# A change to a kernel

A Trainium2 kernel in raw Bass. Each change is traced through the code before it is run; then its result is given, and at the end why.

## The inputs

From the reference program:

~~~python
kernel_name = 'mk_seq_postln_d1_jaxref_r8_d5901f'
_drawn_inputs = setup_inputs
def setup_inputs(seed: int=0):
    np.random.seed(seed)
    _w = jnp.asarray
    def _L0_attn_setup():
        import jax, jax.numpy as jnp
        import numpy as np
        import math
        B, T, C = (2, 256, 256)
        NH, L = (16, 128)
        key = jax.random.key(seed)
        ks = jax.random.split(key, 7)
        s = 0.02
        return {'x': jax.random.normal(ks[0], (B, T, C), dtype=jnp.float32), 'W_lat': jax.random.normal(ks[1], (C, L), dtype=jnp.float32) * s, 'b_lat': jnp.zeros((L,), dtype=jnp.float32), 'W_d': jax.random.normal(ks[2], (C, NH * L), dtype=jnp.float32) * s, 'b_d': jnp.zeros((NH * L,), dtype=jnp.float32), 'W_proj': jax.random.normal(ks[3], (NH * L, C), dtype=jnp.float32) * s, 'b_proj': jnp.zeros((C,), dtype=jnp.float32)}
    _L0_attn_in = _L0_attn_setup()
    def _L0_ffn_setup():
        import jax, jax.numpy as jnp
        import numpy as np
        B, S, D, DFF = (4, 512, 256, 1024)
        CAPACITY_FACTOR = 0.5
        K = int(CAPACITY_FACTOR * S)
        key = jax.random.key(seed)
        ks = jax.random.split(key, 5)
        hidden_states = jax.random.normal(ks[0], (B, S, D), dtype=jnp.float32)
        router_weight = jax.random.normal(ks[1], (D,), dtype=jnp.float32) * 0.02
        router_bias = jnp.zeros((1,), dtype=jnp.float32)
        w1 = jax.random.normal(ks[2], (D, DFF), dtype=jnp.float32) * (1.0 / np.sqrt(D))
        b1 = jnp.zeros((DFF,), dtype=jnp.float32)
        w2 = jax.random.normal(ks[3], (DFF, D), dtype=jnp.float32) * (1.0 / np.sqrt(DFF))
        b2 = jnp.zeros((D,), dtype=jnp.float32)
        return {'hidden_states': hidden_states, 'router_weight': router_weight, 'router_bias': router_bias, 'w1': w1, 'b1': b1, 'w2': w2, 'b2': b2}
    _L0_ffn_in = _L0_ffn_setup()
    _d = {'L0_attn_x': _L0_attn_in['x'], 'L0_attn_W_lat': _L0_attn_in['W_lat'], 'L0_attn_b_lat': _L0_attn_in['b_lat'], 'L0_attn_W_d': _L0_attn_in['W_d'], 'L0_attn_b_d': _L0_attn_in['b_d'], 'L0_attn_W_proj': _L0_attn_in['W_proj'], 'L0_attn_b_proj': _L0_attn_in['b_proj'], 'L0_ffn_router_weight': _L0_ffn_in['router_weight'], 'L0_ffn_router_bias': _L0_ffn_in['router_bias'], 'L0_ffn_w1': _L0_ffn_in['w1'], 'L0_ffn_b1': _L0_ffn_in['b1'], 'L0_ffn_w2': _L0_ffn_in['w2'], 'L0_ffn_b2': _L0_ffn_in['b2']}
    _x0 = _d['L0_attn_x']
    _d['L0_attn_x'] = jax.random.normal(jax.random.fold_in(jax.random.key(seed), 1), (2, 512, 256), dtype=_x0.dtype)
    del _x0
    return _d
def setup_inputs(seed=0):
    import zlib
    import numpy as np
    out = dict(_drawn_inputs(seed))
    spreads = {'L0_attn_b_lat': (0.0, 0.1),
     'L0_attn_b_d': (0.0, 2.0),
     'L0_attn_b_proj': (0.0, 0.1),
     'L0_ffn_b1': (0.0, 0.596),
     'L0_ffn_b2': (0.0, 0.411)}
    factors = {'L0_attn_W_d': 6.639}
    for name, (base, spread) in spreads.items():
        noise = np.random.default_rng([zlib.crc32(name.encode()), seed]).standard_normal(out[name].shape)
        drawn = base * np.exp(spread * noise) if base else spread * noise
        out[name] = jnp.asarray(drawn.astype(out[name].dtype))
    for name, factor in factors.items():
        out[name] = (out[name] * factor).astype(out[name].dtype)
    return out
~~~

## The kernel

This version passes the check below. Parts that the changes do not touch are left out, as marked.

~~~python
import math
from contextlib import ExitStack
import concourse.bass as bass
from concourse import mybir
F32 = mybir.dt.float32
F32R = mybir.dt.float32r
BF16 = mybir.dt.bfloat16
ACT = mybir.ActivationFunctionType
ALU = mybir.AluOpType
AX_X = mybir.AxisListType.X
P = 128
BATCH, SEQ, DIM = 2, 512, 256
HEADS, LAT = 16, 128
FFN = 1024
KEEP = SEQ // 2
TILES = SEQ // P
CH = DIM // P
FCH = FFN // P
RCH = KEEP // P
# ... lines 20 to 28 left out
def mk_layer_kernel(nc, x, W_lat, b_lat, W_d, b_d, W_proj, b_proj, router_w, router_b,
                    w1, b1, w2, b2, out):
    with ExitStack() as top:
        def sb(name, shape, dt=F32, stack=top):
            return stack.enter_context(nc.sbuf_tensor(name, shape, dt))
        def sem(name):
            return top.enter_context(nc.semaphore(name))
        x1 = sb("x1", [P, BATCH * TILES, DIM])
        W2_AT = CH * FFN
# ... lines 38 to 46 stand in the diff
        iota_col = sb("iota_col", [P, RCH])
        B_LAT, B_ONE, BIASES = HEADS, HEADS + 1, HEADS + 1 + FCH
        bias_rows = sb("bias_rows", [BIASES, P])
        bias_cols = sb("bias_cols", [P, BIASES])
        bproj_all = sb("bproj_all", [P, DIM])
        b2_all = sb("b2_all", [P, DIM])
        rw_all = sb("rw_all", [P, DIM])
        rb_all = sb("rb_all", [P, 1])
        zero = sb("zero", [P, 512])
# ... lines 56 to 59 left out
        st = sb("st", [P, BATCH * 2, TILES, 6])
# ... lines 61 to 63 left out
        dots = sb("dots", [P, BATCH, TILES])
        score = sb("score", [P, BATCH, TILES])
        score_row = sb("score_row", [P, SEQ])
        beats = sb("beats", [P, TILES, SEQ], BF16)
        ties = sb("ties", [P, TILES, P], BF16)
# ... lines 69 to 75 stand in the diff
        sel = sb("sel", [P, BATCH * TILES, KEEP], F32R)
        selT = sb("selT", [P, BATCH, RCH, SEQ], F32R)
        bank = [top.enter_context(nc.psum_tensor(f"bank{i}", [P, 512], F32)) for i in range(6)]
        ps_s3, ps_s2, ps_s10, ps_t0, ps_t1, ps_qy = bank
# ... lines 80 to 88 stand in the diff
        kT_ready, kT_done, kT_hi_done, kT_first_done, kT_split = (
            sem(n) for n in ("kT_ready", "kT_done", "kT_hi_done", "kT_first_done", "kT_split"))
        k_turned, k_last_done, k_hi_done, k_split = (
            sem(n) for n in ("k_turned", "k_last_done", "k_hi_done", "k_split"))
        wd_hi_done, wd_split = sem("wd_hi_done"), sem("wd_split")
        wp_hi_done, wp_split = sem("wp_hi_done"), sem("wp_split")
        wf_hi_done, wf_split = sem("wf_hi_done"), sem("wf_split")
        q_ready, q_first_done, q_hi_done, q_lo_done = (
            sem(n) for n in ("q_ready", "q_first_done", "q_hi_done", "q_lo_done"))
        scores_ready, negmax_done, exp_done, rinv_done = (
            sem(n) for n in ("scores_ready", "negmax_done", "exp_done", "rinv_done"))
        norm_act, norm_dve = sem("norm_act"), sem("norm_dve")
        pt_ready, pt_last_done, pt_hi_done, pt_lo_done = (
            sem(n) for n in ("pt_ready", "pt_last_done", "pt_hi_done", "pt_lo_done"))
        y_ready, y_hi_done, y_lo_done = sem("y_ready"), sem("y_hi_done"), sem("y_lo_done")
        proj_done, proj_half, out_taken = sem("proj_done"), sem("proj_half"), sem("out_taken")
        stats_done, aggr_done, var_done, rstd_done, ln_done = (
            sems(n) for n in ("stats_done", "aggr_done", "var_done", "rstd_done", "ln_done"))
        dots_done, score_done, score_turned, score_row_done = (
            sems(n) for n in ("dots_done", "score_done", "score_turned", "score_row_done"))
        compared, rank_row_ready, rank_ready, rank_row_done, rank_done = (
            sems(n) for n in ("compared", "rank_row_ready", "rank_ready", "rank_row_done", "rank_done"))
        sel_done, selT_done, tanh_done, weight_done = (
            sems(n) for n in ("sel_done", "selT_done", "tanh_done", "weight_done"))
        x1_hi_done, x1_split, x1_doubled = sems("x1_hi_done"), sems("x1_split"), sems("x1_doubled")
        gathered, xs_hi_done, xs_split = sems("gathered"), sems("xs_hi_done"), sems("xs_split")
        hid_ready, gelu_done, hid_hi_done, hid_split = (
            sems(n) for n in ("hid_ready", "gelu_done", "hid_hi_done", "hid_split"))
        net_ready, net_hi_done, net_split = (
            sems(n) for n in ("net_ready", "net_hi_done", "net_split"))
        scattered, sum_done, stored = sems("scattered"), sems("sum_done"), sems("stored")
# ... lines 120 to 123 left out
        x_nat = sb("x_nat", [P, BATCH * TILES, DIM], F32, att)
        wlat_raw = sb("wlat_raw", [P, CH, LAT], F32, att)
        wlat_hi, wlat_lo = sb("wlat_hi", [P, CH, LAT], F32R, att), sb("wlat_lo", [P, CH, LAT], F32R, att)
# ... lines 127 to 156 left out
        net_lo = sb("net_lo", [P, BATCH, RCH, DIM], F32R)
        def p_tile(s, j):
            return probs[s][:, P_OFF[j]:P_OFF[j] + (j + 1) * P]
        score_bank = {3: ps_s3[:, :], 2: ps_s2[:, 0:3 * P], 1: ps_s10[:, 2 * P:4 * P], 0: ps_s10[:, 0:P]}
        turns = [([0], ps_t0, ps_t0[:, :], slice(PT_OFF[0], PT_OFF[0] + 4 * P)),
                 ([1], ps_t1, ps_t1[:, 0:3 * P], slice(PT_OFF[1], PT_OFF[1] + 3 * P)),
                 ([3, 2], ps_t0, ps_t0[:, P:3 * P], slice(PT_OFF[2], PT_OFF[2] + 2 * P))]
        class Period:
# ... lines 165 to 168 left out
            def batch(self, k):
                return (self.fixed + k) // HEADS
            def place(self, k):
                return (self.fixed + k) % 2
            def use(self, k):
                return self.turn + (self.fixed + k) // 2
            def head(self, k):
                return self.p + (k - self.batch(k) * HEADS)
        LOOPS = [(3, 5)]
        LAST = UNITS + 2
        def periods(eng, body):
            p = -1
            for first, times in LOOPS + [(LAST, 0)]:
                for q in range(p, first):
                    body(Period(q, q, 0))
                if times:
                    with eng.Fori(0, times) as i:
# ... lines 186 to 191 stand in the diff
        AT_SELECT = AT_RANK_ROW
        WF_PERIODS = [17, 18, 19, 20, 22, 23, 24, 25]
        WF_PART = WF_COLS // len(WF_PERIODS)
        def x1_of(b):
            return x1[:, b * TILES:(b + 1) * TILES, :]
        hidden_banks = [ps_s10, ps_s3, ps_s2, ps_qy]
        def hidden_bank(f):
            return hidden_banks[f % len(hidden_banks)][:, 0:KEEP]
        def net_bank(b, r):
            return ps_out[:, 2 * r + b, :]
        def chosen_bank(c):
            return (ps_s3, ps_s2)[c][:, 0:KEEP]
        ps_kT = ps_out[:, 0:2, :].rearrange("p a d -> p (a d)")
        ps_k = ps_out[:, 2:4, :].rearrange("p a d -> p (a d)")
        block = top.enter_context(nc.Block())
# ... lines 207 to 234 stand in the diff
                    sp.dma_start(wf_raw[:, 0:W2_AT].rearrange("p (c f) -> p c f", c=CH),
                                 w1.rearrange("(c p) f -> p c f", p=P)).then_inc(w1_in, 16)
# ... lines 237 to 249 stand in the diff
                (lh, ll), (rh, rl) = left, right
                pe.matmul(dst, lh, rh, start=first, stop=False, skip_group_check=check)
# ... lines 252 to 266 stand in the diff
                    pe.wait_ge(kT_done, b)
                for c in range(CH):
                    pe.wait_ge(x_split, CH * b + c + 1)
                    last = product(ps_kT, (wlat_hi[:, c, :], wlat_lo[:, c, :]),
                                   (xT_hi[b][:, c, :], xT_lo[b][:, c, :]), c == 0, c == CH - 1)
                last.then_inc(kT_ready, 1)
            def turn_k(b):
                pe.wait_ge(kT_done, b + 1)
                if b:
                    pe.wait_ge(k_split, b)
# ... lines 277 to 282 stand in the diff
            pe.transpose(ps_s2[:, 0:BIASES], bias_rows[:, :], ident[0:BIASES, 0:BIASES]).then_inc(bias_turned, 1)
            project_k(0)
            pe.wait_ge(wd_split, 1)
            for c in range(CH):
                last = product(ps_qy[:, :], (wd_hi[0][:, c, :], wd_lo[0][:, c, :]),
                               (xT_hi[0][:, c, :], xT_lo[0][:, c, :]), c == 0, c == CH - 1)
            last.then_inc(q_ready, 1)
            turn_k(0)
            turn_x(1)
            pe.wait_ge(consts, 2)
            pe.wait_ge(bias_done, 1)
            def scores(at, js):
                p, b, s = at.p, at.batch(0), at.place(0)
# ... lines 296 to 298 left out
                for j in js:
                    n = (j + 1) * P
                    dst = score_bank[j]
# ... lines 302 to 307 left out
                    if j:
                        product(dst, (qT_hi[s][:, t], qT_lo[s][:, t]), (kT_hi[b][:, 0:n], kT_lo[b][:, 0:n]), last=False)
                    else:
                        pe.matmul(dst, qT_first[s][:, :], kT_first[b][:, :], start=True, stop=False)
                    last = pe.matmul(dst[:, t], ident_bf[:, :], mask_bf[:, :], start=False, stop=True)
                    if j != 1:
                        last.then_inc(scores_ready, 1)
            def turn(at, n):
                p, s = at.p, at.place(-1)
                tiles, dst, _, _ = turns[n]
# ... lines 318 to 321 left out
                if n == 1 and at.fixed - 1 in (AT_TURN, AT_RANK_ROW, AT_RANK):
                    pe.wait_ge({AT_TURN: score_row_done, AT_RANK_ROW: rank_row_done, AT_RANK: rank_done}[at.fixed - 1][0], 1)
                if at.fixed == 1 and n < CH:
                    pe.wait_ge(x_split, CH + n + 1)
                a = 0
                for i in tiles:
                    for j in range(i, TILES):
                        last = pe.transpose(dst[:, a:a + P], p_tile(s, j)[:, i * P:(i + 1) * P], ident[:, :])
                        a += P
                last.then_inc(pt_ready, 1)
            def queries(at):
# ... lines 333 to 335 left out
                for c in range(CH):
                    last = product(ps_qy[:, :], (wd_hi[s][:, c, :], wd_lo[s][:, c, :]),
                                   (xT_hi[b][:, c, :], xT_lo[b][:, c, :]), c == 0, c == CH - 1)
                last.then_inc(q_ready, 1)
            def project(at):
                b, s = at.batch(-2), at.place(-2)
                head = at.fixed - 2 - b * HEADS
# ... lines 343 to 350 left out
                for j in range(TILES):
                    t = slice(j * P, (j + 1) * P)
                    last = product(ps_out[:, j, :], (yT_hi[:, t], yT_lo[:, t]), (wp_hi[s][:, :], wp_lo[s][:, :]),
                                   head == 0 and j % 2 == 0, head == HEADS - 1, True)
                    if j == 1 and at.fixed == LAST - 1:
                        last.then_inc(proj_half, 1)
                last.then_inc(proj_done, 1)
            def values(at):
                p, b = at.p, at.batch(-1)
# ... lines 360 to 363 left out
                for i in range(TILES - 1):
# ... lines 365 to 367 left out
                    product(ps_qy[:, SEQ - n:], (k_hi[b][:, i, :], k_lo[b][:, i, :]),
                            (pT_hi[:, t], pT_lo[:, t]), i == 0, False)
                wait(pe, pt_last_done, p)
                pe.matmul(ps_qy[:, SEQ - P:], k_last[b][:, :], pT_last[:, :], start=False, stop=True).then_inc(y_ready, 1)
            def turn_scores(b, dst):
                pe.wait_ge(score_done[b], 1)
                for j in range(TILES):
                    last = pe.transpose(dst[:, j * P:(j + 1) * P], score[:, b, j:j + 1].to_broadcast([P, P]), ident[:, :])
                last.then_inc(score_turned[b], 1)
            def rank_cols(b, dst):
                pe.wait_ge(compared[b], 3 * TILES - 1)
                for j in range(TILES):
                    for i in range(TILES):
                        pe.matmul(dst[:, j:j + 1], beats[:, i, j * P:(j + 1) * P], ones_bf[:, 0:1],
                                  start=(i == 0), stop=False)
# ... lines 383 to 393 stand in the diff
                pe.wait_ge(exp_done, 4 * UNITS)
                if b:
                    pe.wait_ge(xs_split[0], CH)
                    pe.wait_ge(gelu_done[0], FCH)
                for j in range(TILES):
                    pe.wait_ge(sel_done[b], j + 1)
                    for c in range(CH):
                        t, cs = b * TILES + j, slice(c * P, (c + 1) * P)
                        pe.matmul(chosen_bank(c), x1_hi[:, t, cs], sel[:, t, :], start=(j == 0), stop=False,
                                  skip_group_check=True)
                        last = pe.matmul(chosen_bank(c), x1_lo[:, t, cs], sel[:, t, :], start=False,
                                         stop=(j == TILES - 1), skip_group_check=True)
                        if j == TILES - 1:
                            last.then_inc(gathered[b], 1)
            def hidden(b, fs):
                for f in fs:
                    if f == 0:
                        pe.wait_ge(xs_split[b], CH)
                        pe.wait_ge(wf_split, len(WF_PERIODS))
                        if b:
                            pe.wait_ge(gelu_done[0], FCH)
# ... lines 415 to 418 left out
                    for c in range(CH):
                        w = slice(c * FFN + f * P, c * FFN + (f + 1) * P)
                        last = product(hidden_bank(f), (wf_hi[:, w], wf_lo[:, w]),
                                       (xs_hi[:, b, c, :], xs_lo[:, b, c, :]), c == 0, c == CH - 1)
                    last.then_inc(hid_ready[b], 1)
# ... lines 424 to 433 stand in the diff
                        pe.wait_ge(hid_split[b], f + 1)
                    w = slice(W2_AT + f * DIM, W2_AT + (f + 1) * DIM)
                    t = slice(r * P, (r + 1) * P)
                    last = product(net_bank(b, r), (hid_hi[:, b, f, t], hid_lo[:, b, f, t]),
                                   (wf_hi[:, w], wf_lo[:, w]), False, f == FCH - 1, True)
                    if f == FCH - 1:
                        last.then_inc(net_ready[b], 1)
            def scatter(b):
                pe.wait_ge(selT_done[b], RCH)
                if b == 0:
                    pe.wait_ge(rank_done[1], 1)
# ... lines 445 to 447 left out
                for q in range(RCH):
                    pe.wait_ge(net_split[b], q + 1)
                    for j in range(TILES):
                        dst = (ps_t0, ps_t1)[j // 2][:, (j % 2) * DIM:(j % 2 + 1) * DIM]
                        one = selT[:, b, q, j * P:(j + 1) * P]
                        pe.matmul(dst, one, net_hi[:, b, q, :], start=(q == 0 and j % 2 == 0), stop=False,
                                  skip_group_check=True)
                        last = pe.matmul(dst, one, net_lo[:, b, q, :], start=False, stop=(q == RCH - 1),
                                         skip_group_check=True)
                        if j % 2 and q == RCH - 1:
                            last.then_inc(scattered[b], 1)
# ... lines 459 to 508 left out
        def _(act):
# ... lines 510 to 517 left out
            def x_high(b):
                for c in range(CH):
                    act.wait_ge(x_turned, CH * b + c + 1)
                    act.copy(xT_hi[b][:, c, :], (ps_t0, ps_t1)[c][:, :]).then_inc(x_hi_done, 1)
# ... lines 522 to 524 left out
            def k_high(b):
                act.wait_ge(k_turned, b + 1)
                act.copy(k_last[b][:, :], ps_k[:, SEQ - P:]).then_inc(k_last_done, 1)
                act.copy(k_hi[b][:, :, :], ps_k[:, 0:SEQ - P].rearrange("p (j l) -> p j l", l=LAT)).then_inc(k_hi_done, 1)
# ... lines 529 to 540 left out
            def turned(at, n):
                wait(act, pt_ready, at.p * 3 - 2 + n)
                if n == 2:
                    act.copy(pT_last[:, :], ps_t0[:, 0:P]).then_inc(pt_last_done, 1)
                act.copy(pT_hi[:, turns[n][3]], turns[n][2]).then_inc(pt_hi_done, 1)
            def period(at):
# ... lines 547 to 566 left out
                if at.live(0):
                    wait(act, rinv_done, p * 2 + 1)
                    act.mul(p_tile(at.place(0), 3), p_tile(at.place(0), 3),
                            rinv[:, at.place(0), 3:4]).then_inc(norm_act, 1)
# ... lines 571 to 579 left out
                if at.fixed == UNITS - 1:
                    act.wait_ge(consts, CONSTS)
                    act.activation(gelu_first[:, :], zero[:, 0:1], ACT.Gelu_apprx_tanh)
                if at.fixed == UNITS:
                    chosen(0)
            def x1_high(b):
                for half in range(2):
                    t = slice(b * TILES + 2 * half, b * TILES + 2 * half + 2)
                    act.wait_ge(ln_done[b], 2 * half + 2)
                    act.copy(x1_hi[:, t, :], x1[:, t, :]).then_inc(x1_hi_done[b], 1)
            def row_of_scores(b, src):
# ... lines 591 to 593 left out
                act.copy(score_row[:, :], src[:, :]).then_inc(score_row_done[b], 1)
                act.activation(half_tanh[:, b, :], score[:, b, :], ACT.Tanh, bias=0.0, scale=0.5).then_inc(tanh_done[b], 1)
            def row_of_ranks(b, src):
                act.wait_ge(rank_row_ready[b], 1)
                if b:
                    act.wait_ge(selT_done[0], RCH)
                act.copy(rank_row[:, :], src[:, :]).then_inc(rank_row_done[b], 1)
            def col_of_ranks(b, src):
# ... lines 602 to 607 stand in the diff
                if b:
                    act.wait_ge(hid_split[0], f + 1)
                act.activation(hid[:, f, :], hidden_bank(f), ACT.Gelu_apprx_tanh,
                               bias=bias_cols[:, B_ONE + f:B_ONE + f + 1], scale=1.0).then_inc(gelu_done[b], 1)
            def hidden_high(b, f):
# ... lines 613 to 622 stand in the diff
                    act.wait_ge(gathered[b], c + 1)
                    act.copy(xs_hi[:, b, c, :], chosen_bank(c)).then_inc(xs_hi_done[b], 1)
            def net_high(b, r):
                act.wait_ge(net_ready[b], r + 1)
                act.copy(net_hi[:, b, r, :], net_bank(b, r)).then_inc(net_hi_done[b], 1)
            periods(act, period)
            hidden_layer(0)
            row_of_scores(1, ps_t0)
            x1_high(1)
            net_high(0, 0)
            col_of_ranks(1, ps_t0)
            row_of_ranks(1, ps_t1)
# ... lines 635 to 637 left out
            for r in range(RCH):
                net_high(1, r)
        @block.vector
        def _(dve):
            def queries_low(k, place, head):
# ... lines 643 to 648 stand in the diff
                                  xT_hi[b][:, c, :].bitcast(F32), ALU.subtract).then_inc(x_split, 1)
            def kT_bias(b):
                dve.wait_ge(kT_ready, b + 1)
                dve.tensor_scalar(kT[b][:, :], ps_kT, bias_cols[:, B_LAT:B_LAT + 1], None,
                                  ALU.add).then_inc(kT_done, 1)
            def kT_low(b):
                dve.wait_ge(kT_hi_done, b + 1)
                dve.wait_ge(kT_done, b + 1)
                dve.scalar_tensor_tensor(kT_lo[b][:, :], kT[b][:, :], SCALE, kT_hi[b][:, :].bitcast(F32),
                                         ALU.mult, ALU.subtract).then_inc(kT_split, 1)
                dve.tensor_scalar(kT_first[b][:, :], kT[b][:, 0:P], SCALE, None, ALU.mult).then_inc(kT_first_done, 1)
            def k_low(b):
# ... lines 661 to 666 stand in the diff
            dve.tensor_copy(bias_cols[:, :], ps_s2[:, 0:BIASES]).then_inc(bias_done, 1)
            dve.wait_ge(bias_done, 1)
            kT_bias(0)
            kT_low(0)
# ... lines 671 to 673 left out
            def start_x1(b):
                dve.wait_ge(rows_in, 64)
                dve.tensor_tensor(x1_of(b), x_nat[:, b * TILES:(b + 1) * TILES, :],
                                  bproj_all[:, :].unsqueeze(1).broadcast_to([P, TILES, DIM]),
                                  ALU.add).then_inc(x1_started, 1)
            def maxima(at, js):
                s = at.place(0)
# ... lines 681 to 685 left out
            def turned(at, n):
                wait(dve, pt_hi_done, at.p * 3 - 2 + n)
                _, _, src, dst = turns[n]
                dve.tensor_tensor(pT_lo[:, dst], src, pT_hi[:, dst].bitcast(F32), ALU.subtract).then_inc(pt_lo_done, 1)
            def inverse_sums(at, js, exps):
                s = at.place(0)
# ... lines 692 to 699 left out
            def period(at):
                p = at.p
                if at.live(-2):
                    wait(dve, y_hi_done, p - 1)
                    dve.tensor_tensor(yT_lo[:, :], ps_qy[:, :], yT_hi[:, :].bitcast(F32),
                                      ALU.subtract).then_inc(y_lo_done, 1)
# ... lines 706 to 756 left out
            def take_out(b, half):
# ... lines 758 to 760 left out
                dve.tensor_tensor(x1[:, t, :], ps_out[:, 2 * half:2 * half + 2, :], x1[:, t, :],
                                  ALU.add).then_inc(out_taken, 1)
            def layernorm_stats(b, which, half):
                k = which * BATCH + b
                tiles = range(2 * half, 2 * half + 2)
                if which == 0:
                    dve.wait_ge(out_taken, 2 * b + half + 1)
                for j in tiles:
                    if which:
                        dve.wait_ge(sum_done[b], j + 1)
                    dve.bn_stats(st[:, k, j, :], x1[:, b * TILES + j, :]).then_inc(stats_done[b], 1)
                for j in tiles:
                    dve.wait_ge(stats_done[b], which * TILES + j + 1)
                    dve.bn_aggr(mv[:, k, j, :], st[:, k, j, :]).then_inc(aggr_done[b], 1)
                dve.wait_ge(aggr_done[b], which * TILES + 2 * half + 2)
                t = slice(2 * half, 2 * half + 2)
                dve.tensor_scalar(ve[:, k, t], mv[:, k, t, 1], EPS, None, ALU.add).then_inc(var_done[b], 1)
            def layernorm_apply(b, which, half):
                k = which * BATCH + b
                dve.wait_ge(rstd_done[b], 2 * which + half + 1)
                for j in range(2 * half, 2 * half + 2):
                    r = x1[:, b * TILES + j, :]
                    dve.tensor_scalar(r, r, mv[:, k, j, 0:1], rstd[:, k, j:j + 1],
                                      ALU.subtract, ALU.mult).then_inc(ln_done[b], 1)
            def router_dots(b, half):
                if b == 0:
                    dve.wait_ge(consts, CONSTS)
                for j in range(2 * half, 2 * half + 2):
                    dve.wait_ge(ln_done[b], j + 1)
                    dve.scalar_tensor_tensor(sel[:, b * TILES + j, :], x1[:, b * TILES + j, :], 1.0,
                                             rw_all[:, :], ALU.mult, ALU.mult,
                                             accum_out=dots[:, b, j:j + 1]).then_inc(dots_done[b], 1)
            def router_scores(b):
                dve.wait_ge(dots_done[b], TILES)
                dve.tensor_scalar(score[:, b, :], dots[:, b, :], rb_all[:, 0:1], None, ALU.add).then_inc(score_done[b], 1)
# ... lines 796 to 802 stand in the diff
                                      ALU.is_lt).then_inc(compared[b], 1)
                    if own < SEQ:
                        dve.tensor_scalar(beats[:, t, own:], score_row[:, own:], mine, None,
                                          ALU.is_le).then_inc(compared[b], 1)
                    dve.scalar_tensor_tensor(ties[:, t, :], score_row[:, t * P:own], mine, earlier[:, :],
                                             ALU.is_equal, ALU.mult).then_inc(compared[b], 1)
            def select(b):
                dve.wait_ge(rank_done[b], 1)
                for j in range(TILES):
                    dve.tensor_scalar(sel[:, b * TILES + j, :], iota_row[:, :], rank[:, j:j + 1], None,
                                      ALU.is_equal).then_inc(sel_done[b], 1)
            def select_turned(b):
                dve.wait_ge(rank_row_done[b], 1)
                for q in range(RCH):
                    dve.tensor_scalar(selT[:, b, q, :], rank_row[:, :], iota_col[:, q:q + 1], None,
                                      ALU.is_equal).then_inc(selT_done[b], 1)
            def weights(b):
                dve.wait_ge(tanh_done[b], 1)
                dve.tensor_scalar(weight[:, b, :], half_tanh[:, b, :], 0.5, 0.5, ALU.mult, ALU.add).then_inc(weight_done[b], 1)
            def chosen_low(b):
                for c in range(CH):
                    dve.wait_ge(xs_hi_done[b], c + 1)
                    dve.tensor_tensor(xs_lo[:, b, c, :], chosen_bank(c),
                                      xs_hi[:, b, c, :].bitcast(F32), ALU.subtract).then_inc(xs_split[b], 1)
            def net_low(b, r):
                dve.wait_ge(net_hi_done[b], r + 1)
                dve.tensor_tensor(net_lo[:, b, r, :], net_bank(b, r), net_hi[:, b, r, :].bitcast(F32),
                                  ALU.subtract).then_inc(net_split[b], 1)
            def add_up(b, j):
# ... lines 832 to 834 left out
                r = x1[:, b * TILES + j, :]
                dve.wait_ge(scattered[b], j // 2 + 1)
                dve.scalar_tensor_tensor(r, (ps_t0, ps_t1)[j // 2][:, (j % 2) * DIM:(j % 2 + 1) * DIM],
                                         weight[:, b, j:j + 1], r, ALU.mult, ALU.add).then_inc(sum_done[b], 1)
            periods(dve, period)
            for half in range(2):
                take_out(1, half)
                layernorm_stats(1, 0, half)
# ... lines 843 to 847 left out
            net_low(0, 0)
            select(1)
            net_low(0, 1)
            chosen_low(1)
            select_turned(1)
            weights(1)
            for f in range(FCH):
                dve.wait_ge(hid_hi_done[1], f + 1)
                dve.tensor_tensor(hid_lo[:, 1, f, :], hid[:, f, :], hid_hi[:, 1, f, :].bitcast(F32),
# ... lines 857 to 868 stand in the diff
                layernorm_stats(1, 1, half)
            for half in range(2):
                layernorm_apply(1, 1, half)
# ... lines 872 to 879 stand in the diff
                wait(pool, wd_in[place], (use + 1) * 16)
                wait(pool, q_ready, unit - 1)
                split(wd_hi[place][:], wd_lo[place][:], wd_raw[place][:], wd_hi_done, wd_split, unit)
            pool.memset(ident[:, :], 0.0).then_inc(filled, 1)
            pool.memset(zero[:, :], 0.0).then_inc(filled, 1)
# ... lines 885 to 892 stand in the diff
            pool.wait_ge(filled, 4)
            pool.affine_select(out=mask_bf[:, :], in_=mask_bf[:, :], compare_op=ALU.is_ge, fill=MASKED, base=0,
                               pattern=[[-1, P]], channel_multiplier=1).then_inc(consts, 1)
            pool.wait_ge(ident_done, 1)
            pool.tensor_copy(ident_bf[:, :], ident[:, :]).then_inc(consts, 1)
            pool.affine_select(out=earlier[:, :], in_=earlier[:, :], compare_op=ALU.is_gt, fill=0.0,
                               base=0, pattern=[[1, P]], channel_multiplier=-1).then_inc(consts, 1)
            def period(at):
                if at.live(2):
                    split_wd(at.p + 2, at.place(2), at.use(2))
                if at.live(-1):
                    s = at.place(-1)
                    wait(pool, wp_in[s], (at.use(-1) + 1) * 16)
                    wait(pool, proj_done, at.p - 2)
                    split(wp_hi[s][:], wp_lo[s][:], wp_raw[s][:], wp_hi_done, wp_split, at.p - 1)
                if at.fixed == 1:
                    pool.memset(ones_bf[:, :], 1.0).then_inc(consts, 1)
                    pool.iota(iota_row[:, :], pattern=[[1, KEEP]], base=0, channel_multiplier=0,
                              allow_small_or_imprecise_dtypes=True).then_inc(consts, 1)
# ... lines 912 to 918 stand in the diff
                        pool.wait_ge(w1_in, 16)
                        pool.wait_ge(w2_in, 16)
                    part = slice(n * WF_PART, (n + 1) * WF_PART)
                    split(wf_hi[:, part], wf_lo[:, part], wf_raw[:, part], wf_hi_done, wf_split, n)
                if at.fixed == AT_STATS:
                    for half in range(2):
                        inverse_deviation(0, 0, half)
# ... lines 926 to 929 left out
            def inverse_deviation(b, which, half):
                k = which * BATCH + b
                t = slice(2 * half, 2 * half + 2)
                pool.wait_ge(consts, CONSTS)
                pool.wait_ge(var_done[b], 2 * which + half + 1)
                pool.tensor_tensor(rstd[:, k, t], ve[:, k, t], minus_half[:, t], ALU.pow).then_inc(rstd_done[b], 1)
            def x1_low(b, half):
                t = slice(b * TILES + 2 * half, b * TILES + 2 * half + 2)
                pool.wait_ge(x1_hi_done[b], half + 1)
                pool.tensor_tensor(x1_lo[:, t, :], x1[:, t, :], x1_hi[:, t, :].bitcast(F32),
                                   ALU.subtract).then_inc(x1_split[b], 1)
            def double_x1(b):
                pool.wait_ge(x1_split[b], 2)
                pool.wait_ge(dots_done[b], TILES)
                pool.tensor_tensor(x1_of(b), x1_of(b), x1_of(b), ALU.add).then_inc(x1_doubled[b], 1)
            def hidden_low(f):
                pool.wait_ge(hid_hi_done[0], f + 1)
                pool.tensor_tensor(hid_lo[:, 0, f, :], hid[:, f, :], hid_hi[:, 0, f, :].bitcast(F32),
# ... lines 948 to 955 stand in the diff
            double_x1(1)
            for b in range(BATCH):
                for half in range(2):
                    inverse_deviation(b, 1, half)
# ... lines 960 to 963 left out
def kernel(**inputs):
# ... lines 965 to 969 left out
    for name in _INS:
        a = np.ascontiguousarray(inputs[name])
        arrays[f"in_{name}"] = a
        args.append(nc.dram_tensor(f"in_{name}", a.shape, mybir.dt.from_np(a.dtype), kind="ExternalInput").ap())
    out = nc.dram_tensor("out", (BATCH, SEQ, DIM), F32, kind="ExternalOutput").ap()
# ... lines 975 to 977 left out
~~~

## The check

Each version is built for the chip and then run in the instruction-level simulator with its race detector on. The run must end, and the outputs must be finite and agree with the reference within bounds. A version can fail by a data race, a semaphore race, a deadlock, NaN or inf, wrong values, a read of memory that it has not written, or a refusal by the build. The simulator fills memory that was never written with NaN and refuses most reads of bytes that still belong to an earlier tile.

## Change 1, to the kernel above

~~~diff
--- before.py
+++ after.py
@@ -38,9 +38,10 @@
         WF_COLS = W2_AT + FCH * DIM
         wf_raw = sb("wf_raw", [P, WF_COLS])
         wf_hi, wf_lo = (sb(n, [P, WF_COLS], F32R) for n in ("wf_hi", "wf_lo"))
+        still = sb("still", [P, SEQ], BF16)
         ident = sb("ident", [P, P])
         ident_bf = sb("ident_bf", [P, P], BF16)
-        ones_bf = sb("ones_bf", [P, P], BF16)
+        ones_bf = sb("ones_bf", [P, 1], BF16)
         mask_bf = sb("mask_bf", [P, P], BF16)
         earlier = sb("earlier", [P, P], BF16)
         iota_row = sb("iota_row", [P, KEEP])
@@ -69,7 +70,8 @@
         rank_row = sb("rank_row", [P, SEQ])
         rank = sb("rank", [P, TILES])
         half_tanh = sb("half_tanh", [P, BATCH, TILES])
-        ones_row = sb("ones_row", [1, P])
+        ones_row = sb("ones_row", [1, P], F32R)
+        b2_hi, b2_lo = sb("b2_hi", [1, DIM], F32R), sb("b2_lo", [1, DIM], F32R)
         weight = sb("weight", [P, BATCH, TILES])
         x1_hi = sb("x1_hi", [P, BATCH * TILES, DIM], F32R)
         x1_lo = sb("x1_lo", [P, BATCH * TILES, DIM], F32R)
@@ -80,9 +82,12 @@
         ps_out = top.enter_context(nc.psum_tensor("ps_out", [P, TILES, DIM], F32))
         def sems(name):
             return [sem(f"{name}{b}") for b in range(BATCH)]
-        x_in, wd_in, wp_in = sems("x_in"), sems("wd_in"), sems("wp_in")
+        x_in = [[sem(f"x_in{b}_{half}") for half in range(2)] for b in range(BATCH)]
+        wd_in, wp_in = sems("wd_in"), sems("wp_in")
         wlat_in, bias_in, rows_in, w1_in, w2_in = (sem(n) for n in ("wlat_in", "bias_in", "rows_in", "w1_in", "w2_in"))
-        filled, ident_done, consts = sem("filled"), sem("ident_done"), sem("consts")
+        still_filled, filled, ident_done, consts = (
+            sem(n) for n in ("still_filled", "filled", "ident_done", "consts"))
+        b2_hi_done, b2_split = sem("b2_hi_done"), sem("b2_split")
         bias_turned, bias_done = sem("bias_turned"), sem("bias_done")
         wlat_hi_done, wlat_split = sem("wlat_hi_done"), sem("wlat_split")
         x_turned, x_hi_done, x_split, x1_started = sem("x_turned"), sem("x_hi_done"), sem("x_split"), sem("x1_started")
@@ -186,6 +191,7 @@
                         for q in range(first, first + 2):
                             body(Period(i * 2 + q, q, i))
                 p = first + 2 * times
+        WAKING = 9
         CONSTS = 8
         (AT_STATS, AT_APPLY, AT_SCORE, AT_TURN, AT_COMPARE, AT_COMPARE_2, AT_RANK, AT_RANK_ROW,
          AT_SELECT_T) = range(HEADS + 2, HEADS + 11)
@@ -207,28 +213,31 @@
         @block.sync
         def _(sp):
             wd = W_d.rearrange("(c p) n -> p c n", p=P)
-            def load_wd(unit, place, head, batch):
+            def load_wd(unit, place, head):
                 wait(sp, wd_split, unit - 1)
                 sp.dma_start(wd_raw[place][:], wd[:, :, bass.ds(head * LAT, LAT)]).then_inc(wd_in[place], 16)
             def load_wp(unit, place, head):
                 wait(sp, wp_split, unit - 1)
                 sp.dma_start(wp_raw[place][:], W_proj[bass.ds(head * LAT, LAT), :]).then_inc(wp_in[place], 16)
-            for j in range(0, TILES, 2):
-                sp.dma_start(x_nat[:, j:j + 2, :], x[0, j * P:(j + 2) * P].rearrange("(j p) d -> p j d", p=P)).then_inc(x_in[0], 16)
+            def load_x(b):
+                for j in range(0, TILES, 2):
+                    sp.dma_start(x_nat[:, b * TILES + j:b * TILES + j + 2, :],
+                                 x[b, j * P:(j + 2) * P].rearrange("(j p) d -> p j d", p=P)).then_inc(x_in[b][j // 2], 16)
+            load_x(0)
             sp.dma_start(wlat_raw[:], W_lat.rearrange("(c p) l -> p c l", p=P)).then_inc(wlat_in, 16)
+            load_wd(0, 0, 0)
             sp.dma_start(bias_rows[0:HEADS, :], b_d.rearrange("(h l) -> h l", l=LAT)).then_inc(bias_in, 16)
             sp.dma_start(bias_rows[B_LAT:B_LAT + 1, :], b_lat.rearrange("(a l) -> a l", a=1)).then_inc(bias_in, 16)
             sp.dma_start(bias_rows[B_ONE:B_ONE + FCH, :], b1.rearrange("(f l) -> f l", l=P)).then_inc(bias_in, 16)
-            for u in range(2):
-                load_wd(u, u, u, 0)
-            sp.dma_start(x_nat[:, TILES:2 * TILES, :], x[1].rearrange("(j p) d -> p j d", p=P)).then_inc(x_in[1], 16)
+            load_wd(1, 1, 1)
+            load_x(1)
             load_wp(0, 0, 0)
             for dst, src in ((bproj_all, b_proj), (b2_all, b2), (rw_all, router_w), (rb_all, router_b)):
                 n = src.shape[0]
                 sp.dma_start(dst[:], src.rearrange("(a n) -> a n", a=1).broadcast_to([P, n])).then_inc(rows_in, 16)
             def period(at):
                 if at.live(3) and at.fixed >= -1:
-                    load_wd(at.p + 3, at.place(3), at.head(3), at.batch(3))
+                    load_wd(at.p + 3, at.place(3), at.head(3))
                 if at.live(0) and at.fixed >= 1:
                     load_wp(at.p, at.place(0), at.head(0))
                 if at.fixed == 1:
@@ -237,13 +246,13 @@
                     sp.dma_start(wf_raw[:, W2_AT:].rearrange("p (f d) -> p f d", f=FCH),
                                  w2.rearrange("(f p) d -> p f d", p=P)).then_inc(w2_in, 16)
             periods(sp, period)
+            STORES = [(0, 0, 2), (0, 2, 4), (1, 0, 2), (1, 2, 3), (1, 3, 4)]
+            for b, j0, j1 in STORES:
+                sp.wait_ge(ln_done[b], TILES + j1)
+                sp.dma_start(out[b, j0 * P:j1 * P].rearrange("(j p) d -> p j d", p=P),
+                             x1[:, b * TILES + j0:b * TILES + j1, :]).then_inc(stored[b], 16)
             for b in range(BATCH):
-                for half in range(2):
-                    sp.wait_ge(ln_done[b], TILES + 2 * (half + 1))
-                    sp.dma_start(out[b, half * 2 * P:(half + 1) * 2 * P].rearrange("(j p) d -> p j d", p=P),
-                                 x1[:, b * TILES + 2 * half:b * TILES + 2 * half + 2, :]).then_inc(stored[b], 16)
-            for b in range(BATCH):
-                sp.wait_ge(stored[b], 32)
+                sp.wait_ge(stored[b], 16 * len([st for st in STORES if st[0] == b]))
         @block.tensor
         def _(pe):
             def product(dst, left, right, first=True, last=True, check=False):
@@ -252,15 +261,17 @@
                 pe.matmul(dst, lh, rl, start=False, stop=False, skip_group_check=check)
                 return pe.matmul(dst, ll, rh, start=False, stop=last, skip_group_check=check)
             def turn_x(b):
-                pe.wait_ge(x_in[b], 32 if b == 0 else 16)
-                for c in range(CH):
-                    dst = (ps_t0, ps_t1)[c]
-                    if b:
-                        pe.wait_ge(x_split, c + 1)
-                    for j in range(TILES):
-                        last = pe.transpose(dst[:, j * P:(j + 1) * P],
-                                            x_nat[:, b * TILES + j, c * P:(c + 1) * P], ident[:, :])
-                    last.then_inc(x_turned, 1)
+                for half in range(2):
+                    pe.wait_ge(x_in[b][half], 16)
+                    for c in range(CH):
+                        dst = (ps_t0, ps_t1)[c]
+                        if b and half == 0:
+                            pe.wait_ge(x_split, c + 1)
+                        for j in range(2 * half, 2 * half + 2):
+                            last = pe.transpose(dst[:, j * P:(j + 1) * P],
+                                                x_nat[:, b * TILES + j, c * P:(c + 1) * P], ident[:, :])
+                        if half:
+                            last.then_inc(x_turned, 1)
             def project_k(b):
                 pe.wait_ge(wlat_split, 1)
                 if b:
@@ -277,6 +288,9 @@
                 for j in range(TILES):
                     last = pe.transpose(ps_k[:, j * P:(j + 1) * P], kT[b][:, j * P:(j + 1) * P], ident[:, :])
                 last.then_inc(k_turned, 1)
+            pe.wait_ge(still_filled, 1)
+            for _ in range(WAKING):
+                pe.matmul(ps_s3[:, :], still[:, 0:P], still[:, :], start=True, stop=True)
             pe.wait_ge(ident_done, 1)
             turn_x(0)
             pe.wait_ge(bias_in, 48)
@@ -383,11 +397,9 @@
                     last = pe.matmul(dst[:, j:j + 1], ties[:, j, :], ones_bf[:, 0:1], start=False, stop=True)
                 last.then_inc(rank_ready[b], 1)
             def rank_rows(b, dst):
+                pe.wait_ge(rank_done[b], 1)
                 for j in range(TILES):
-                    pe.matmul(dst[:, :], ones_bf[:, :], beats[:, j, :], start=(j == 0), stop=False)
-                for j in range(TILES):
-                    last = pe.matmul(dst[:, j * P:(j + 1) * P], ones_bf[:, :], ties[:, j, :], start=False,
-                                     stop=(j == TILES - 1))
+                    last = pe.transpose(dst[:, j * P:(j + 1) * P], rank[:, j:j + 1].to_broadcast([P, P]), ident[:, :])
                 last.then_inc(rank_row_ready[b], 1)
             def gather(b):
                 pe.wait_ge(x1_split[b], 2)
@@ -424,10 +436,12 @@
             def start_net():
                 pe.wait_ge(out_taken, 2 * BATCH)
                 pe.wait_ge(consts, CONSTS)
+                pe.wait_ge(b2_split, 1)
                 for r in range(RCH):
-                    for b in range(BATCH):
-                        pe.matmul(net_bank(b, r), ones_row[:, :], b2_all[0:1, :], start=(b == 0), stop=False,
-                                  skip_group_check=True)
+                    for part in (b2_hi, b2_lo):
+                        pe.matmul(ps_out[:, 2 * r:2 * r + 2, :], ones_row[:, :],
+                                  part[:, :].unsqueeze(1).broadcast_to([1, BATCH, DIM]), start=part is b2_hi,
+                                  stop=False, skip_group_check=True)
             def net_out(b, r, fs=range(FCH)):
                 for f in fs:
                     if r == 0:
@@ -602,6 +616,7 @@
                 act.wait_ge(rank_ready[b], 1)
                 if b:
                     act.wait_ge(sel_done[0], TILES)
+                    act.wait_ge(rank_row_ready[0], 1)
                 act.copy(rank[:, :], src[:, 0:TILES]).then_inc(rank_done[b], 1)
             def gelu(b, f):
                 act.wait_ge(hid_ready[b], f + 1)
@@ -613,10 +628,12 @@
                 act.wait_ge(gelu_done[b], f + 1)
                 act.copy(hid_hi[:, b, f, :], hid[:, f, :]).then_inc(hid_hi_done[b], 1)
             def hidden_layer(b):
-                gelu(b, 0)
-                for f in range(1, FCH):
+                for f in range(FCH):
                     gelu(b, f)
-                    hidden_high(b, f - 1)
+                    if f and not (b == 0 and f == 2):
+                        hidden_high(b, f - 1)
+                    if b == 0 and f == 1:
+                        hidden_high(b, f)
                 hidden_high(b, FCH - 1)
             def chosen(b):
                 for c in range(CH):
@@ -643,6 +660,7 @@
                 wait(dve, q_hi_done, k + 1)
                 dve.scalar_tensor_tensor(qT_lo[place][:, P:], ps_qy[:, P:], bias_cols[:, bass.ds(head, 1)],
                                          qT_hi[place][:, P:].bitcast(F32), ALU.add, ALU.subtract).then_inc(q_lo_done, 1)
+            dve.memset(still[:, :], 0.0).then_inc(still_filled, 1)
             def x_low(b, c):
                 dve.wait_ge(x_hi_done, CH * b + c + 1)
                 dve.tensor_tensor(xT_lo[b][:, c, :], (ps_t0, ps_t1)[c][:, :],
@@ -661,6 +679,10 @@
                 dve.wait_ge(k_hi_done, b + 1)
                 dve.tensor_tensor(k_lo[b][:, :, :], ps_k[:, 0:SEQ - P].rearrange("p (j l) -> p j l", l=LAT),
                                   k_hi[b][:, :, :].bitcast(F32), ALU.subtract).then_inc(k_split, 1)
+            dve.wait_ge(wlat_in, 16)
+            dve.tensor_copy(wlat_hi[:], wlat_raw[:]).then_inc(wlat_hi_done, 1)
+            dve.wait_ge(wlat_hi_done, 1)
+            dve.tensor_tensor(wlat_lo[:], wlat_raw[:], wlat_hi[:].bitcast(F32), ALU.subtract).then_inc(wlat_split, 1)
             for c in range(CH):
                 x_low(0, c)
             dve.wait_ge(bias_turned, 1)
@@ -796,7 +818,7 @@
             def compare(b, tiles):
                 dve.wait_ge(score_row_done[b], 1)
                 if b:
-                    dve.wait_ge(rank_row_ready[0], 1)
+                    dve.wait_ge(rank_ready[0], 1)
                 for t in tiles:
                     mine, own = score[:, b, t:t + 1], (t + 1) * P
                     dve.tensor_scalar(beats[:, t, 0:own], score_row[:, 0:own], mine, None,
@@ -857,12 +879,12 @@
                                   ALU.subtract).then_inc(hid_split[1], 1)
                 if f < TILES:
                     add_up(0, f)
-                elif f in (TILES, TILES + 2):
-                    layernorm_stats(0, 1, (f - TILES) // 2)
+            for half in range(2):
+                layernorm_stats(0, 1, half)
+            net_low(1, 0)
             for half in range(2):
                 layernorm_apply(0, 1, half)
-            for r in range(RCH):
-                net_low(1, r)
+            net_low(1, 1)
             for half in range(2):
                 for j in range(2 * half, 2 * half + 2):
                     add_up(1, j)
@@ -872,8 +894,10 @@
         @block.gpsimd
         def _(pool):
             def split(hi, lo, src, hi_done, split_done, number):
-                pool.tensor_tensor(hi, src, zero[:, 0:src.free_size()].rearrange("p (a c) -> p a c", a=src.shape[1]) if len(src.shape) == 3 else
-                                   zero[:, 0:src.free_size()], ALU.add).then_inc(hi_done, 1)
+                nothing = zero[0:src.shape[0], 0:src.free_size()]
+                if len(src.shape) == 3:
+                    nothing = nothing.rearrange("p (a c) -> p a c", a=src.shape[1])
+                pool.tensor_tensor(hi, src, nothing, ALU.add).then_inc(hi_done, 1)
                 wait(pool, hi_done, number + 1)
                 pool.tensor_tensor(lo, src, hi.bitcast(F32), ALU.subtract).then_inc(split_done, 1)
             def split_wd(unit, place, use):
@@ -885,8 +909,6 @@
             pool.wait_ge(filled, 2)
             pool.affine_select(out=ident[:, :], in_=ident[:, :], compare_op=ALU.not_equal, fill=1.0, base=0,
                                pattern=[[-1, P]], channel_multiplier=1).then_inc(ident_done, 1)
-            pool.wait_ge(wlat_in, 16)
-            split(wlat_hi[:], wlat_lo[:], wlat_raw[:], wlat_hi_done, wlat_split, 0)
             split_wd(0, 0, 0)
             pool.memset(mask_bf[:, :], 0.0).then_inc(filled, 1)
             pool.memset(earlier[:, :], 1.0).then_inc(filled, 1)
@@ -912,7 +934,9 @@
                     pool.iota(iota_col[:, :], pattern=[[P, RCH]], base=0, channel_multiplier=1,
                               allow_small_or_imprecise_dtypes=True).then_inc(consts, 1)
                     pool.memset(minus_half[:, :], -0.5).then_inc(consts, 1)
-                    pool.memset(ones_row[:, :], 1.0).then_inc(consts, 1)
+                    pool.memset(ones_row[:, :].bitcast(F32), 1.0).then_inc(consts, 1)
+                    pool.wait_ge(rows_in, 64)
+                    split(b2_hi[:, :], b2_lo[:, :], b2_all[0:1, :], b2_hi_done, b2_split, 0)
                 if at.fixed in WF_PERIODS:
                     n = WF_PERIODS.index(at.fixed)
                     if n == 0:
@@ -948,8 +972,8 @@
                                    ALU.subtract).then_inc(hid_split[0], 1)
             periods(pool, period)
             for f in range(FCH):
-                if f in (2, 4):
-                    inverse_deviation(1, 0, f // 2 - 1)
+                if f in (2, 3):
+                    inverse_deviation(1, 0, f - 2)
                 hidden_low(f)
             for half in range(2):
                 x1_low(1, half)
~~~

### Trace

1. Hunks in order.
 - SBUF: `still` [P,512] BF16 added, `ones_bf` narrowed to [P,1], `ones_row` made F32R, `b2_hi`/`b2_lo` [1,256] F32R added.
 - Semaphores: `x_in` becomes [b][half]; `still_filled`, `b2_hi_done`, `b2_split` added.
 - SP: `load_wd` loses an argument, loads are reordered, the store list has five entries.
 - PE: `turn_x` goes by half; nine matmuls into `ps_s3`; `rank_rows` transposes `rank`; `start_net` uses b2 in two parts over a whole bank of `ps_out`.
 - ACT: extra wait in `col_of_ranks`; `hidden_layer` reordered.
 - DVE: memset of `still`, the wlat split, a different wait in `compare`, reordered tail.
 - Pool: `split` generalised, wlat split removed, b2 split added, `inverse_deviation(1, 0, ...)` moved.

2. Space and semaphores. `still` adds 1024 bytes, the two b2 parts 1024 each, `ones_bf` gives back 254: about 2.8 KiB per partition. Many allocations are left out, so no total can be formed. The printed semaphore lists come to roughly 130 names, against the 256 on the core, of which some are reserved.

3. `still` and the waking matmuls. Who writes `still` first? `dve.memset(still[:, :], 0.0).then_inc(still_filled, 1)` is DVE's first instruction and waits for nothing; PE waits for 1. Operands are bf16 [128,128] and [128,512], output 512 fp32, one bank. Nobody reads `ps_s3` before scores tile 3, whose `product` starts with `start=True`. The zeros are cleared away there.

4. `turn_x`. For b=0: half 0 waits `x_in[0][0]` 16 and transposes j=0,1 into `ps_t0`, then `ps_t1`; half 1 waits `x_in[0][1]` 16, does j=2,3 and increments `x_turned` to 1 after c=0 and 2 after c=1. ACT's `x_high` waits `CH * b + c + 1` = 1, 2, so each read comes after all four blocks. PE does not return to `ps_t0` after the first increment, so ACT's read meets no PE write there. For b=1, before the first write to each bank: `pe.wait_ge(x_split, c + 1)`, which covers DVE's `x_low` and, behind it, ACT's copy. Half 1 needs no second wait. Each `x_in` semaphore carries one DMA, so 16 means all data.

5. SP's loads. `load_wd(0, 0, 0)` and `load_wd(1, 1, 1)` call `wait` on `wd_split` with -1 and 0, and neither call holds SP. The period call passes three arguments too. Unit 2 is loaded at p=-1. No load before the periods depends on another engine's progress.

6. wlat on DVE. `dve.wait_ge(wlat_in, 16)`, a copy to F32R, a wait on `wlat_hi_done`, then the subtraction raising `wlat_split`. The read-after-write on one engine is covered by that wait, which the Trainium skill's VectorE page demands. `project_k` waits `wlat_split` 1. The pool lost the block with its wait; the next `split_wd(0, 0, 0)` needs `zero`, covered by `pool.wait_ge(filled, 2)`, and its own `wd_in`. Does DVE now block something PE needs? `wlat_in` comes from an unconditional DMA, so no cycle.

7. b2 split. At `fixed == 1`, which runs once, the pool waits `rows_in` 64: four DMAs of 16, issued before SP's period loop. `src` is `b2_all[0:1, :]`, shape [1,256], and `nothing` is `zero[0:1, 0:256]`. `number` is 0, so it waits `b2_hi_done` 1 before the low part. The other callers still fit: a wf part is 4096/8 = 512 columns, exactly the width of `zero`; wd is 3-D and rearranged as before. `consts` still reaches 3 + 5 = 8.

8. `start_net`. Waits: `out_taken` 4, `consts` 8, `b2_split` 1. Output `ps_out[:, 2*r:2*r+2, :]` is 2 x 256 fp32 = 2 KiB, bank r, 512 columns; the moving operand is [1,2,256] with a repeated middle step, a read only. The hi matmul starts and sets every column's bit, the lo one adds. `net_out` then adds with `first=False`. By the PSUM page of the Trainium skill the start clears just that bank, so r=1 does not disturb r=0. Both operands are F32R. Is 1.0 written through `ones_row[:, :].bitcast(F32)` legal for an F32R reader? The value is exactly representable; the Trainium skill does not say whether a builder checks how such bytes were produced. This stays a small refusal risk.

9. `rank_rows`. Transposing `rank[:, j:j+1]` broadcast to [P,P] gives dst[m, j*128+n] = rank[n, j], the wanted row on every partition, the same form as `turn_scores`. `pe.wait_ge(rank_done[b], 1)` orders ACT's write before the read. Is `rank` overwritten early by batch 1? `col_of_ranks(1)` waits `sel_done[0]` 4 and now `rank_row_ready[0]` 1, incremented on the last transpose. `beats` and `ties` are now read by `rank_cols` alone, and `dve.wait_ge(rank_ready[0], 1)` follows its last matmul; matmuls finish in program order. `ones_bf` is used only as `[:, 0:1]`, which still exists.

10. Deadlock through that new wait? For batch 0, PE's `turn` n=1 in period AT_RANK_ROW already waits `rank_done`, which ACT supplies from the rank columns made a period earlier. For batch 1, ACT runs `net_high(0, 0)`, `col_of_ranks(1, ...)`, `row_of_ranks(1, ...)`. PE must have issued `net_out(0, 0)` and `rank_cols(1)` before `rank_rows(1)`. Those PE calls are left out; the ACT and DVE orders fit that sequence, and no printed line contradicts it.

11. `hidden_layer(0)`: gelu 0; gelu 1, high 0, high 1; gelu 2; gelu 3, high 2; up to gelu 7, high 6; then high 7. All eight once, in rising order, so `hid_hi_done` counts match f. For b=1 the old order remains. Pool: deviation half 0 at f=2, half 1 at f=3, needing `var_done[1]` 1 and 2. DVE's printed loop does both `layernorm_stats(1, 0, half)` together, on `out_taken` and not on any `hid_split[0]`. The earlier place closes no cycle.

12. DVE tail. The f loop runs `add_up(0, 0..3)`, so `sum_done[0]` is 4 before the moved stats. `net_low(1, 0)` waits `net_hi_done[1]` 1, from PE's net on `hid_split[1]`, all 8 raised in the loop. `layernorm_apply(0, 1, ...)` waits `rstd_done[0]` 3 and 4, from the pool's final loop, whose first two turns are batch 0. Then `net_low(1, 1)`, which releases `scatter(1)`'s second half. PE waits for batch 0's final layer norm only through DVE's order, at `scatter(1)`'s second half, and that layer norm needs nothing from `scatter(1)`.

13. Stores wait `ln_done` at 6, 8 for b=0 and 6, 7, 8 for b=1; DVE raises it once per tile in order. The final waits are 32 and 48, full totals, so sharing `stored[b]` hides nothing. The comprehension's `st` stays local.

14. Weighing. No printed line leads to a fault. The riskiest new access is PE's read of `rank`, closed by `pe.wait_ge(rank_done[b], 1)` and `act.wait_ge(rank_row_ready[0], 1)`. Left over are PE's hidden tail order (deadlock) and the F32 memset of an F32R operand (refusal). The forecast is that the version passes.

Verdict before the run: it passes the check (chance of passing: 84 in 100).

### Result

The version passed the check.

## Why change 1 passed

A near version failed with a semaphore race:

~~~text
SemaphoreRace: PE (I-225) waits for semaphore $100 x_in0 >= 16, which can be met by SP (I-52) (incremented it to 16) and also by SP (I-53) (incremented it to 32): on hardware the wait may pass after either.
~~~

From that version to this one:

~~~diff
--- before.py
+++ after.py
@@ -83,5 +83,6 @@
         def sems(name):
             return [sem(f"{name}{b}") for b in range(BATCH)]
-        x_in, wd_in, wp_in = sems("x_in"), sems("wd_in"), sems("wp_in")
+        x_in = [[sem(f"x_in{b}_{half}") for half in range(2)] for b in range(BATCH)]
+        wd_in, wp_in = sems("wd_in"), sems("wp_in")
         wlat_in, bias_in, rows_in, w1_in, w2_in = (sem(n) for n in ("wlat_in", "bias_in", "rows_in", "w1_in", "w2_in"))
         still_filled, filled, ident_done, consts = (
@@ -222,5 +223,5 @@
                 for j in range(0, TILES, 2):
                     sp.dma_start(x_nat[:, b * TILES + j:b * TILES + j + 2, :],
-                                 x[b, j * P:(j + 2) * P].rearrange("(j p) d -> p j d", p=P)).then_inc(x_in[b], 16)
+                                 x[b, j * P:(j + 2) * P].rearrange("(j p) d -> p j d", p=P)).then_inc(x_in[b][j // 2], 16)
             load_x(0)
             sp.dma_start(wlat_raw[:], W_lat.rearrange("(c p) l -> p c l", p=P)).then_inc(wlat_in, 16)
@@ -262,5 +263,5 @@
             def turn_x(b):
                 for half in range(2):
-                    pe.wait_ge(x_in[b], 16 * (half + 1))
+                    pe.wait_ge(x_in[b][half], 16)
                     for c in range(CH):
                         dst = (ps_t0, ps_t1)[c]
~~~

The place most easily broken is `turn_x`, which now starts on half of `x_nat` before the other half has landed. `load_x(0)` issues two DMAs back to back. With one semaphore per batch, the first-half wait was `pe.wait_ge(x_in[b], 16 * (half + 1))`, that is 16. The message says this wait on `x_in0` can be met by SP (I-52) and by SP (I-53), likely the first and second half of the load.

The race rule comes from the message: a wait must not be one that an increment it did not count can also meet, unless that increment is ordered after the wait or after the increments that the wait counted. The Trainium skill's DMA page gives the chip's reason. The 16 engines finish independently, and with two DMAs in flight on one semaphore a later DMA's increments can fill the count before the earlier data has landed. Page and message agree.

The passing version gives each half its own semaphore: `.then_inc(x_in[b][j // 2], 16)` and `pe.wait_ge(x_in[b][half], 16)`. One DMA feeds each, and 16 is its full count. The kernel before the change also put both DMAs on one semaphore, but it waited for 32, the total, before any transpose.

The store semaphores are shared too, safely: `stored[b]` is awaited at 32 and 48, again the totals. The simulator pass settles nothing about the chip (not run).

The trace in hindsight. Step 4 decided the near version's point: "Each x_in semaphore carries one DMA, so 16 means all data." That is the reason the race is gone, although the trace did not spell out the hazard and step 14 ranked the read of `rank` as riskier. The recount agrees: 130 semaphores, 2818 added bytes, `consts` 3 + 5 = 8, `wf` part 512 columns, store waits 6, 8 and 6, 7, 8.

Two doubts rested on what is not printed. Step 10 relied on PE's left-out tail calls; the pass shows no deadlock. Step 8 left open the `bitcast(F32)` memset of `ones_row`; the pass shows the build accepts it. Step 2 formed no space total; the build found room.

To carry over. When a change lets a consumer start on part of a load that several DMAs bring in, check that each partial wait has a semaphore fed by one DMA, or that every increment it does not count is ordered after the wait or after the increments it counts; a semaphore shared by DMAs whose increments are not ordered in either way is safe only when awaited at their full total. `wd_in` is shared and awaited in steps of 16, but there `load_wd` waits on `wd_split` before it issues the next DMA to the same place.
